# A change to a kernel

A Trainium2 kernel in Tile for eight cores. Each change is traced through the code before it is run; then its result is given, and at the end why.

## The inputs

From the reference program:

~~~python
kernel_name = 'mk_prb_d1_jaxref_r8_639fe7'
~~~

The reference program's inputs, by name, type and shape, before any split over the cores:

~~~text
L0_attn_x: bfloat16 [32, 256, 128]
L0_attn_W_el: bfloat16 [128, 24]
L0_attn_b_el: bfloat16 [24]
L0_attn_W_le: bfloat16 [24, 128]
L0_attn_b_le: bfloat16 [128]
L0_ffn_router_w: bfloat16 [8, 128]
L0_ffn_w1: bfloat16 [8, 512, 128]
L0_ffn_b1: bfloat16 [8, 512]
L0_ffn_w2: bfloat16 [8, 128, 512]
L0_ffn_b2: bfloat16 [8, 128]
~~~

## The kernel

This version passes the check below.

~~~python
import numpy as np
import ml_dtypes
import concourse.bass as bass
from concourse import mybir
from concourse.libnrt import (
    TRN2_NUM_CORES_PER_NODE,
    PhysicalAddress,
    get_dma_mask_from_physical,
    logical_to_physical_core_id,
)
F32 = mybir.dt.float32
BF16 = mybir.dt.bfloat16
ALU = mybir.AluOpType
ACTF = mybir.ActivationFunctionType
AX = mybir.AxisListType
ENG = mybir.EngineType
P = 128
NC = 8
E = 8
J = 8
CHUNKS = [(0, 4), (4, 2), (6, 2)]
LAG = 5
AHEAD = 4
OWN = 2
U = 3
C = 128
NODE = TRN2_NUM_CORES_PER_NODE
_A = np.array([[1, 1, 1, 0, 1, 1, 1, 0, 0, 0, 1, 1], [1, 1, 0, 1, 1, 1, 0, 0, 0, 1, 1, 0], [1, 0, 1, 1, 1, 0, 0, 0, 1, 1, 0, 1], [0, 1, 1, 1, 0, 0, 0, 1, 1, 0, 1, 1], [0, 0, 0, 0, 1, 1, 1, 1, 1, 1, 1, 1], [1, 1, 1, 1, 0, 0, 0, 0, 0, 0, 0, 0], [0, 0, 0, 0, 1, 1, 1, 1, 0, 0, 0, 0], [1, 1, 0, 0, 1, 1, 0, 0, 1, 1, 0, 0], [1, 0, 1, 0, 1, 0, 1, 0, 1, 0, 1, 0], [0, 1, 0, 1, 0, 1, 0, 1, 0, 1, 0, 1], [1, 0, 0, 1, 1, 0, 0, 1, 1, 0, 0, 1], [0, 1, 1, 0, 0, 1, 1, 0, 0, 1, 1, 0]], dtype=np.float32)
def input_shard_spec():
    return {"L0_attn_x": (("core_a", "core_b", "hbm"), None, None)}
def _const_f32():
    out = np.zeros((128, 117), np.float64)
    ka = np.abs(np.fft.fftfreq(128)).astype(np.float32).astype(np.float64) + 1e-8
    out[:, 0] = -0.5 * ka
    out[:, 1] = -0.1 * ka * ka
    out[:, 2] = np.pi - ka
    out[:, 3] = np.pi / 2 + ka
    lx = np.log(np.array([2.0, 4.0, 8.0, 16.0, 32.0]))
    n = 5.0
    den = n * np.sum(lx * lx) - np.sum(lx) ** 2
    out[:, 4:9] = -(n * lx - np.sum(lx)) / den
    out[:, 9:17] = np.arange(8)
    for g in range(4):
        out[g:96:4, 17 + g] = 1.0
    for j in range(8):
        out[j:64:8, 21 + j] = 1.0
    flat = np.arange(8)[None, :] * 128 + np.arange(128)[:, None]
    for i, size in enumerate((4, 16, 64, 256, 1024)):
        out[:, 29 + 8 * i : 37 + 8 * i] = (flat < size) / size
        out[:, 69 + 8 * i : 77 + 8 * i] = flat < size
    out[:8, 109:117] = np.eye(8)
    return out.astype(np.float32)
def _const_cas():
    k = np.arange(128)
    ang = 2 * np.pi * np.outer(k, k) / 128
    cas = np.cos(ang) + np.sin(ang)
    return np.concatenate([cas, cas - cas[:, 0:1]], axis=1).astype(np.float32)
def _const_bf16():
    out = np.zeros((128, 3, 128), np.float32)
    out[:, 0, :] = np.eye(128)
    H = np.concatenate([_A.T, np.eye(12, dtype=np.float32)], axis=1)
    for g in range(4):
        for jj in range(12):
            for i in range(20):
                out[i * 4 + g, 1, jj * 4 + g] = H[jj, i]
            for i in range(12):
                out[jj * 4 + g, 2, i * 4 + g] = 1.0
    return out.astype(ml_dtypes.bfloat16)
def kernel(tc, ins, outs):
    nc = tc.nc
    ins = {k: v[tuple(slice(None) for _ in v.shape)] for k, v in ins.items()}
    x = ins["L0_attn_x"]
    w_el, b_el = ins["L0_attn_W_el"], ins["L0_attn_b_el"]
    w_le, b_le = ins["L0_attn_W_le"], ins["L0_attn_b_le"]
    rw, w1, b1 = ins["L0_ffn_router_w"], ins["L0_ffn_w1"], ins["L0_ffn_b1"]
    w2, b2 = ins["L0_ffn_w2"], ins["L0_ffn_b2"]
    out = outs[0][:, :, :]
    cf_d = nc.inline_tensor(_const_f32(), "ecc_cf")
    cs_d = nc.inline_tensor(_const_cas(), "ecc_cas")
    cb_d = nc.inline_tensor(_const_bf16(), "ecc_cb")
    v = nc.vector
    a = nc.scalar
    import contextlib
    with contextlib.ExitStack() as st:
        const = st.enter_context(tc.tile_pool(name="const", bufs=1))
        work = st.enter_context(tc.tile_pool(name="work", bufs=1))
        hpool = st.enter_context(tc.tile_pool(name="hpool", bufs=12))
        xpool = st.enter_context(tc.tile_pool(name="xpool", bufs=4))
        dram = st.enter_context(tc.tile_pool(name="dram", bufs=1, space=bass.MemoryType.DRAM))
        ph = st.enter_context(tc.tile_pool(name="ph", bufs=4, space=bass.MemoryType.PSUM))
        py = st.enter_context(tc.tile_pool(name="py", bufs=2, space=bass.MemoryType.PSUM))
        pm = st.enter_context(tc.tile_pool(name="pm", bufs=2, space=bass.MemoryType.PSUM))
        st.enter_context(tc.manual_schedule(engines={ENG.PE, ENG.DVE, ENG.Activation, ENG.Pool, ENG.SP}))
        def misc(shape, dt):
            return pm.tile(shape, dt, tag="m", name="m")
        NS = (E - OWN) // 2
        xh = work.tile([8, C], BF16, name="xh")
        xhg = work.tile([8, NC, C], BF16, name="xhg")
        cf = const.tile([P, 117], F32, name="cf")
        cas = const.tile([P, 256], F32, name="cas")
        cb = const.tile([P, 3, P], BF16, name="cb")
        W1n = work.tile([P, OWN, 4, C], BF16, name="w1n")
        W2n = work.tile([P, OWN, 512], BF16, name="w2n")
        W1p = [work.tile([P, 4, C], BF16, name=f"w1p{e}") for e in range(OWN)]
        S1n = work.tile([P, NS, C], BF16, name="s1n")
        S1p = work.tile([P, NS, C], BF16, name="s1p")
        S2n = work.tile([P, NS, C], BF16, name="s2n")
        b1s = work.tile([P, NS], BF16, name="b1s")
        mine = work.tile([P, 2 * NS, P], BF16, name="mine")
        every = work.tile([P, NC, 2 * NS, P], BF16, name="every")
        w1v = w1.rearrange("e (p k) c -> p e k c", k=4)
        w2v = w2.rearrange("e c f -> c e f")
        b1b = const.tile([P, OWN, 4], BF16, name="b1b")
        rwT = const.tile([P, E], BF16, name="rwT")
        wel = const.tile([P, 24], BF16, name="wel")
        bel = const.tile([1, 24], BF16, name="bel")
        ble = const.tile([1, C], BF16, name="ble")
        wle = const.tile([P, C], BF16, name="wle")
        b2r = const.tile([P, C], BF16, name="b2r")
        x_core = x.flatten_outer_dims()
        GT = work.tile([P, P], BF16, name="GT")
        xa = work.tile([P, 4, C], BF16, name="xa")
        xb = work.tile([P, 2, 2, C], BF16, name="xb")
        xs = [xa[:], xb[:, 0], xb[:, 1]]
        xtile = lambda j: xa[:, j, :] if j < 4 else xb[:, (j - 4) // 2, j % 2, :]
        with nc.allow_non_contiguous_dma(reason="small strided loads"):
            a.dma_start(out=cb[:], in_=cb_d[:, :, :])
            nc.sync.dma_start(out=xa[:], in_=x_core[0:512, :].rearrange("(p j) c -> p j c", j=4))
            a.dma_start(out=W1n[:, 0], in_=w1v[:, 0])
            nc.sync.dma_start(out=xb[:], in_=x_core[512:1024, :].rearrange("(h p j) c -> p h j c", h=2, j=2))
            a.dma_start(out=W2n[:, 0], in_=w2v[:, 0])
            pid = nc.sync.partition_id()
            a.dma_start(out=b1b[:], in_=b1[0:OWN].rearrange("e (p k) -> p e k", k=4))
            a.dma_start(out=rwT[:], in_=rw.rearrange("e c -> c e"))
            e0 = pid // 4 * NS + OWN
            kb = pid % 4
            nc.sync.dma_start(
                out=S1n[:], in_=w1.rearrange("e (k p) c -> k p e c", k=4)[bass.ds(kb, 1), :, bass.ds(e0, NS), :].rearrange("k p e c -> (k p) e c")
            )
            nc.sync.dma_start(
                out=S2n[:], in_=w2.rearrange("e c (k f) -> k c e f", k=4)[bass.ds(kb, 1), :, bass.ds(e0, NS), :].rearrange("k c e f -> (k c) e f")
            )
            nc.sync.dma_start(
                out=b1s[:], in_=b1.rearrange("e (k p) -> k p e", k=4)[bass.ds(kb, 1), :, bass.ds(e0, NS)].rearrange("k p e -> (k p) e")
            )
            nc.sync.dma_start(out=W1n[:, 1:OWN], in_=w1v[:, 1:OWN])
            nc.sync.dma_start(out=W2n[:, 1:OWN], in_=w2v[:, 1:OWN])
            nc.sync.dma_start(out=cf[:], in_=cf_d[:, :])
            nc.sync.dma_start(out=cas[:], in_=cs_d[:, :])
            nc.gpsimd.dma_start(out=xh[:], in_=x_core[0:8, :])
            nc.gpsimd.dma_start(out=wel[:], in_=w_el[:, :])
            nc.gpsimd.dma_start(out=bel[:], in_=b_el.unsqueeze(0))
            nc.gpsimd.dma_start(out=ble[:], in_=b_le.unsqueeze(0))
            nc.gpsimd.memset(wle[:], 0.0)
            nc.gpsimd.memset(b2r[:], 0.0)
            nc.gpsimd.memset(GT[:], 0.0)
        ident = cb[:, 0, :]
        ones_f = const.tile([P, P], F32, name="ones_f")
        ones_b = const.tile([P, P], BF16, name="ones_b")
        epsT = const.tile([P, 1], F32, name="epsT")
        XN = work.tile([P, J, C], BF16, name="XN")
        v.memset(ones_b[:], 1.0)
        v.memset(epsT[:], 1e-5)
        v.memset(XN[:, :, 0:1], 1.0)
        v.memset(ones_f[:], 1.0)
        a.preload_act_table_set("natural_log_exp_and_others")
        warm = ph.tile([P, 512], F32, name="h", tag="h")
        for i in range(24):
            nc.tensor.matmul(warm[:, 0:128], lhsT=ones_b[:], rhs=ones_b[:], start=True, stop=True)
        STEP = 0.53
        clock = {"s": 0.0, "v": 0.5, "step": 0}
        done = set()
        def busy(t, k="v"):
            clock[k] = max(clock[k], clock["step"] * STEP) + t
        def pick(cs, cv, first=None):
            now = clock["step"] * STEP
            k = first if first and "G" not in done else "s" if max(clock["s"], now) + cs <= max(clock["v"], now) + cv else "v"
            busy(cs if k == "s" else cv, k)
            return k
        def copy(dst, src, k):
            if k == "s":
                a.copy(dst, src)
            else:
                v.tensor_copy(dst, src)
        W1T, W2T = {}, {}
        for e in range(OWN, E):
            g, i = (e - OWN) // NS, (e - OWN) % NS
            W1T[e], W2T[e] = every[:, 4 * g : 4 * g + 4, i, :], every[:, 4 * g : 4 * g + 4, NS + i, :]
        def shift_w(dst, src, eng):
            n = src.shape[1]
            eng.tensor_tensor(out=dst[:, :, 1:C], in0=src[:, :, 1:C], in1=src[:, :, 0:1].broadcast_to([P, n, C - 1]), op=ALU.subtract)
        def transposes(t, o, src, n=4):
            for k in range(n):
                nc.tensor.transpose(t[:, o + k, :], src(k), ident)
        def own_w(e, t):
            transposes(t, 4, lambda k: W2n[:, e, :].rearrange("c (p k) -> c k p", k=4)[:, k, :])
            transposes(t, 0, lambda k: W1p[e][:, k, :])
            wt = work.tile([P, 8, P], BF16, name=f"wt{e}")
            W1T[e], W2T[e] = wt[:, 0:4, :], wt[:, 4:8, :]
            return wt
        mv = work.tile([P, J, 2], F32, name="mv")
        rstd = work.tile([P, J], F32, name="rstd")
        xnTh = [work.tile([P, 512], BF16, name=f"xnT{h}") for h in range(2)]
        xTh = [work.tile([P, 512], BF16, name=f"xT{h}") for h in range(2)]
        xnT = [xnTh[0][:], xnTh[1][:, 0:256], xnTh[1][:, 256:512]]
        st6 = work.tile([P, J + 1, 6], F32, name="st6")
        mvh = work.tile([8, 2], F32, name="mvh")
        rh = work.tile([8, 1], F32, name="rh")
        s8 = work.tile([8, C], F32, name="s8")
        def raw_transpose(h):
            t = misc([P, 4, P], BF16)
            transposes(t, 0, lambda k: xtile(4 * h + k))
            return t
        def stats(js):
            for j in js:
                v.bn_stats(st6[:, j, :], xtile(j))
            for j in js:
                v.bn_aggr(mv[:, j, :], st6[:, j, :])
        def rs(dst, var, eps):
            a.activation(dst, var, ACTF.Ln, bias=eps, scale=1.0)
            a.activation(dst, dst, ACTF.Exp, scale=-0.5)
        def normalize(j):
            v.tensor_scalar(out=XN[:, j, 1:C], in0=xtile(j)[:, 1:C], scalar1=mv[:, j, 0:1],
                            scalar2=rstd[:, j : j + 1], op0=ALU.subtract, op1=ALU.mult)
        B = [P, J, E]
        rt = misc([P, 72], F32)
        flat = lambda t: t[:].rearrange("p j t -> p (j t)")
        tr = ph.tile([P, 4, P], BF16, name="h", tag="h")
        transposes(tr, 0, lambda k: xtile(k))
        a.copy(xTh[0][:], flat(tr))
        stats(range(4))
        shift_w(W1p[0], W1n[:, 0], v)
        v.tensor_copy(W1p[0][:, :, 0:1], b1b[:, 0, :].unsqueeze(2))
        rs(rstd[:, 0:4], mv[:, 0:4, 1], epsT[:])
        tr1 = ph.tile([P, 4, P], BF16, name="h", tag="h")
        transposes(tr1, 0, lambda k: xtile(4 + k))
        tw = ph.tile([P, 8, P], BF16, name="h", tag="h")
        wt0 = own_w(0, tw)
        a.copy(wt0[:], tw[:])
        for j in range(4):
            normalize(j)
        cols = tc.collective(replica_groups=[list(range(NC))], shared_outs=[xhg[:], every[:]], sems=2)
        cc = cols.__enter__()
        cc.remote_dma_broadcast_einops(xhg[:], xh[:], remote_sem=cc.sems[0], repeat="R p f -> S p R f")
        nc.gpsimd.tensor_copy(W1p[1][:, :, 0:1], b1b[:, 1, :].unsqueeze(2))
        nc.gpsimd.tensor_copy(S1p[:, :, 0:1], b1s[:].unsqueeze(2))
        shift_w(S1p, S1n, nc.gpsimd)
        shift_w(W1p[1], W1n[:, 1], nc.gpsimd)
        tn = misc([P, 4, P], BF16)
        transposes(tn, 0, lambda k: XN[:, k, :])
        ts = ph.tile([P, 2 * NS, P], BF16, name="h", tag="h")
        transposes(ts, NS, lambda k: S2n[:, k, :], NS)
        transposes(ts, 0, lambda k: S1p[:, k, :], NS)
        v.tensor_copy(xTh[1][:], flat(tr1))
        a.copy(xnTh[0][:], flat(tn))
        v.tensor_copy(mine[:], ts[:])
        cc.remote_dma_broadcast_einops(every[:], mine[:], remote_sem=cc.sems[1], repeat="R p b f -> S p R b f")
        cc.wait_inc(cc.sems[0], 16, acquire=[xhg[:]])
        cc.wait_inc(cc.sems[1], 16, acquire=[every[:]])
        cols.__exit__(None, None, None)
        nc.tensor.matmul(rt[:, 64:72], lhsT=ones_b[:], rhs=rwT[:], start=True, stop=True)
        for j in range(J):
            nc.tensor.matmul(rt[:, 8 * j : 8 * j + 8], lhsT=xTh[j // 4][:, (j % 4) * P : (j % 4) * P + P],
                             rhs=rwT[:], start=True, stop=True)
        tw1 = misc([P, 8, P], BF16)
        wt1 = own_w(1, tw1)
        stats((4, 5, 6, 7))
        rs(rstd[:, 4:8], mv[:, 4:8, 1], epsT[:])
        acc = work.tile([P, J, C], F32, name="acc")
        ob = [work.tile([P, n, C], BF16, name=f"ob{c}") for c, (_, n) in enumerate(CHUNKS)]
        G = work.tile(B, F32, name="G")
        gd = dram.tile([E, J * P], BF16, name="gd")
        gBh = [work.tile([P, E - U, 512], BF16, name=f"gB{h}") for h in range(2)]
        gB = [gBh[0][:], gBh[1][:, :, 0:256], gBh[1][:, :, 256:512]]
        Cm = work.tile([P, P], BF16, name="Cm")
        CWg = work.tile([P, 4, P], BF16, name="CWg")
        welf = const.tile([P, 24], F32, name="welf")
        corr = work.tile([P, 256], BF16, name="corr")
        wlg = const.tile([P, 4, C], BF16, name="wlg")
        b2g = const.tile([P, J, C], BF16, name="b2g")
        with nc.allow_non_contiguous_dma(reason="small strided loads"):
            nc.gpsimd.dma_start(out=wle[0:96, :], in_=w_le.unsqueeze(1).broadcast_to([24, 4, C]))
            nc.gpsimd.dma_start(out=b2r[0:64, :], in_=b2.unsqueeze(1).broadcast_to([E, 8, C]))
        nc.gpsimd.memset(CWg[:], 0.0)
        nc.gpsimd.tensor_copy(welf[:], wel[:])
        nc.gpsimd.tensor_tensor(out=wlg[:], in0=wle[:].unsqueeze(1).broadcast_to([P, 4, C]),
                                in1=cf[:, 17:21].unsqueeze(2).broadcast_to([P, 4, C]), op=ALU.mult)
        nc.gpsimd.tensor_tensor(out=b2g[:], in0=b2r[:].unsqueeze(1).broadcast_to([P, J, C]),
                                in1=cf[:, 21:29].unsqueeze(2).broadcast_to([P, J, C]), op=ALU.mult)
        def second_half():
            t = misc([P, 4, P], BF16)
            for j in range(4, 8):
                normalize(j)
                yield 0.23, 0
            yield 0, 1
            transposes(t, 0, lambda k: XN[:, 4 + k, :])
            yield 0, 1
            v.tensor_copy(xnTh[1][:], t[:].rearrange("p j t -> p (j t)"))
            done.add("xn1")
            yield 0.33, 0
        def router():
            L = work.tile(B, F32, name="L")
            S = work.tile([P, J], F32, name="S")
            T1 = work.tile(B, F32, name="T1")
            OH = work.tile(B, F32, name="OH")
            EX = work.tile(B, F32, name="EX")
            EX2 = work.tile(B, F32, name="EX2")
            Z = work.tile([P, J], F32, name="Z")
            M8 = work.tile(B, F32, name="M8")
            IX = work.tile(B, mybir.dt.uint16, name="IX")
            bj = lambda t: t.unsqueeze(1).broadcast_to(B)
            be = lambda t: t.unsqueeze(2).broadcast_to(B)
            v.tensor_tensor(out=T1[:], in0=bj(rt[:, 64:72]), in1=be(mv[:, :, 0]), op=ALU.mult)
            yield 0.14, 0
            v.tensor_tensor(out=L[:], in0=rt[:, 0:64].rearrange("p (j e) -> p j e", e=E), in1=T1[:], op=ALU.subtract)
            yield 0.14, 0
            for j in range(J):
                v.max(M8[:, j, :], L[:, j, :])
                if j % 2:
                    yield 0.15, 0
            v.tensor_tensor(out=T1[:], in0=L[:], in1=be(M8[:, :, 0]), op=ALU.subtract)
            yield 0.14, 0
            for j in range(J):
                v.max_index(IX[:, j, :], M8[:, j, :], L[:, j, :])
                if j == 1:
                    v.tensor_tensor(out=T1[:], in0=T1[:], in1=be(rstd[:]), op=ALU.mult)
                if j % 2:
                    yield 0.2, 0
            a.activation(EX[:], T1[:], ACTF.Exp)
            v.tensor_tensor(out=OH[:], in0=bj(cf[:, 9:17]), in1=be(IX[:, :, 0]), op=ALU.is_equal)
            yield 0.14, 0
            v.tensor_tensor(out=L[:], in0=bj(cf[:, 9:17]), in1=be(IX[:, :, 1]), op=ALU.is_equal)
            yield 0.14, 0
            v.tensor_tensor(out=OH[:], in0=OH[:], in1=L[:], op=ALU.add)
            yield 0.14, 1
            v.tensor_tensor(out=EX2[:], in0=EX[:], in1=OH[:], op=ALU.mult)
            yield 0.14, 0
            v.tensor_reduce(out=Z[:], in_=EX[:], axis=AX.X, op=ALU.add)
            yield 0.14, 0
            v.tensor_reduce(out=S[:], in_=EX2[:], axis=AX.X, op=ALU.add)
            yield 0.14, 0
            v.scalar_tensor_tensor(out=S[:], in0=Z[:], scalar=1e-9, in1=S[:], op0=ALU.mult, op1=ALU.add)
            yield 0.1, 0
            v.reciprocal(S[:], S[:])
            yield 0.12, 0
            gb = work.tile([P, E, J], BF16, name="gb")
            v.tensor_tensor(out=gb[:].rearrange("p e j -> p j e"), in0=EX2[:], in1=be(S[:]), op=ALU.mult)
            yield 0.14, 0
            v.tensor_tensor(out=G[:], in0=EX2[:], in1=be(S[:]), op=ALU.mult)
            done.add("G")
            yield 0.14, 2
            t2 = misc([64, P], BF16)
            nc.tensor.transpose(t2[:], gb[:].rearrange("p e j -> p (e j)"), ident)
            yield 0, 1
            v.tensor_copy(GT[0:64, :], t2[:])
            nc.sync.dma_start(out=gd[:].rearrange("e (j p) -> (e j) p", j=J), in_=GT[0:64, :])
            for e0, e1 in ((U, U + 1), (U + 1, E)):
                for h in range(2):
                    nc.sync.dma_start(out=gBh[h][:, e0 - U : e1 - U, :],
                                      in_=gd[e0:e1, h * 512 : h * 512 + 512].unsqueeze(0).broadcast_to([P, e1 - e0, 512]))
            done.add("gB")
            yield 0.13, 0
        def fractal():
            D5 = [P, 5, 8]
            b5 = lambda t: t.unsqueeze(1).broadcast_to(D5)
            sT = work.tile([P, 8], F32, name="sT")
            pr = work.tile(D5, F32, name="pr")
            mean = work.tile([P, 5], F32, name="mean")
            ly = work.tile([P, 5], F32, name="ly")
            D = work.tile([P, 1], F32, name="D")
            wd = work.tile([P, 1], F32, name="wd")
            ar = work.tile([P, 2], F32, name="ar")
            v.bn_stats(st6[0:8, J, :], xhg[:, 0, :])
            v.bn_aggr(mvh[:], st6[0:8, J, :])
            yield 0.3, 2
            rs(rh[:], mvh[:, 1:2], epsT[0:8, :])
            yield 0, 2
            v.tensor_scalar(out=s8[:], in0=xhg[:, 0, :], scalar1=mvh[:, 0:1], scalar2=rh[:], op0=ALU.subtract, op1=ALU.mult)
            yield 0.26, 3
            t = misc([P, 512], F32)
            nc.tensor.matmul(t[:, 0:8], lhsT=s8[:], rhs=cf[0:8, 109:117], start=True, stop=True)
            yield 0, 1
            v.tensor_copy(sT[:], t[:, 0:8])
            yield 0.07, 0
            v.tensor_tensor(out=pr[:], in0=b5(sT[:]), in1=cf[:, 29:69].rearrange("p (i r) -> p i r", r=8), op=ALU.mult)
            yield 0.11, 3
            nc.tensor.matmul(t[:, 64:104], lhsT=ones_f[:], rhs=pr[:].rearrange("p i r -> p (i r)"), start=True, stop=True)
            yield 0, 1
            v.tensor_reduce(out=mean[:], in_=t[:, 64:104].rearrange("p (i r) -> p i r", r=8), axis=AX.X, op=ALU.add)
            yield 0.11, 0
            v.tensor_tensor(out=pr[:], in0=b5(sT[:]), in1=mean[:].unsqueeze(2).broadcast_to(D5), op=ALU.is_gt)
            yield 0.11, 0
            v.tensor_tensor(out=pr[:], in0=pr[:], in1=cf[:, 69:109].rearrange("p (i r) -> p i r", r=8), op=ALU.mult)
            yield 0.11, 3
            nc.tensor.matmul(t[:, 128:168], lhsT=ones_f[:], rhs=pr[:].rearrange("p i r -> p (i r)"), start=True, stop=True)
            yield 0, 1
            v.tensor_reduce(out=ly[:], in_=t[:, 128:168].rearrange("p (i r) -> p i r", r=8), axis=AX.X, op=ALU.add)
            yield 0.11, 0
            v.tensor_scalar_max(ly[:], ly[:], 1.0)
            yield 0.07, 3
            a.activation(ly[:], ly[:], ACTF.Ln)
            yield 0, 2
            v.tensor_tensor(out=ly[:], in0=ly[:], in1=cf[:, 4:9], op=ALU.mult)
            v.tensor_reduce(out=D[:], in_=ly[:], axis=AX.X, op=ALU.add)
            v.tensor_scalar(out=D[:], in0=D[:], scalar1=1.0, scalar2=2.0, op0=ALU.max, op1=ALU.min)
            v.tensor_scalar(out=wd[:], in0=D[:], scalar1=0.2, scalar2=1.0, op0=ALU.mult, op1=ALU.add)
            v.scalar_tensor_tensor(out=ar[:], in0=cf[:, 0:2], scalar=D[:], in1=cf[:, 2:4], op0=ALU.mult, op1=ALU.add)
            v.tensor_tensor(out=wd[:], in0=wd[:], in1=D[:], op=ALU.mult)
            v.tensor_scalar(out=ar[:], in0=ar[:], scalar1=wd[:], scalar2=None, op0=ALU.subtract)
            yield 0.7, 3
            a.activation(ar[:], ar[:], ACTF.Sin)
            busy(1.4, "s")
            nc.tensor.matmul(t[:, 256:280], lhsT=cas[:, 0:128], rhs=welf[:], start=True, stop=True)
            yield 0, 4
            f = work.tile([P, 1], F32, name="f")
            v.tensor_tensor(out=f[:], in0=ar[:, 0:1], in1=ar[:, 1:2], op=ALU.mult)
            vv = work.tile([P, 24], F32, name="vv")
            v.tensor_scalar(out=vv[:], in0=t[:, 256:280], scalar1=f[:], scalar2=1.0 / 128, op0=ALU.mult, op1=ALU.mult)
            cs = work.tile([P, P], F32, name="cs")
            v.tensor_scalar(out=cs[:], in0=cas[:, 0:128], scalar1=f[:], scalar2=1.0 / 128, op0=ALU.mult, op1=ALU.mult)
            yield 0.5, 3
            t4 = misc([P, 160], F32)
            nc.tensor.matmul(t4[:, 128:152], lhsT=cas[:, 128:256], rhs=vv[:], start=True, stop=False)
            nc.tensor.matmul(t4[:, 128:152], lhsT=ident[0:1, :], rhs=bel[:], start=False, stop=True)
            nc.tensor.matmul(t4[:, 0:128], lhsT=cas[:, 128:256], rhs=cs[:], start=True, stop=False)
            nc.tensor.matmul(t4[:, 0:128], lhsT=ident[0:1, :], rhs=ble[:], start=False, stop=True)
            yield 0, 1
            for g in range(4):
                v.tensor_copy(CWg[:, g, g:96:4], t4[:, 128:152])
            v.tensor_copy(Cm[:], t4[:, 0:128])
            yield 0.55, 2
            t = misc([P, 512], F32)
            parts = [xnTh[g // 2][:, (g % 2) * 256 : (g % 2) * 256 + 256] for g in range(4)]
            for g in range(4):
                nc.tensor.matmul(t[:, 0:256], lhsT=CWg[:, g, :], rhs=parts[g], start=(g == 0), stop=(g == 3))
            yield 0, 1
            bits = work.tile([P, 256], BF16, name="bits")
            v.tensor_scalar(out=bits[:], in0=t[:, 0:256], scalar1=0.0, scalar2=None, op0=ALU.is_gt)
            yield 0.33, 2
            nc.tensor.matmul(t[:, 256:512], lhsT=cb[:, 1, :], rhs=bits[:], start=True, stop=True)
            yield 0, 1
            syn = work.tile([P, 256], BF16, name="syn")
            v.tensor_scalar(out=syn[:], in0=t[:, 256:512], scalar1=0.5, scalar2=None, op0=ALU.is_gt)
            yield 0.33, 2
            t3 = misc([P, 256], F32)
            nc.tensor.matmul(t3[:], lhsT=cb[:, 2, :], rhs=syn[:], start=True, stop=True)
            yield 0, 1
            fix = work.tile([P, 256], BF16, name="fix")
            v.scalar_tensor_tensor(out=fix[:], in0=t3[:], scalar=3.5, in1=syn[:], op0=ALU.is_le, op1=ALU.mult)
            v.tensor_tensor(out=corr[:], in0=bits[:], in1=fix[:], op=ALU.not_equal)
            done.add("corr")
            yield 0.2, 0
        streams = {"router": [router(), 0], "xn1": [second_half(), 0], "fractal": [fractal(), 0]}
        def advance(name):
            d = next(streams[name][0], None)
            if d is None:
                del streams[name]
            else:
                busy(1.4 * d[0])
                streams[name][1] = clock["step"] + d[1]
        def pump():
            clock["v"] = max(clock["v"], clock["step"] * STEP)
            first = True
            while True:
                ran = False
                for name in list(streams):
                    if streams[name][1] <= clock["step"] and (first or clock["v"] < (clock["step"] + 1) * STEP):
                        advance(name)
                        ran = True
                first = False
                if not ran:
                    break
        def need(what, name):
            while what not in done:
                advance(name)
        yacc, opened = {}, set()
        def acc_mm(c, q, lhsT, rhs, last=False):
            nc.tensor.matmul(yacc[c][:, q, :], lhsT=lhsT, rhs=rhs, start=c not in opened, stop=last, skip_group_check=True)
            opened.add(c)
        def base(c):
            j0, n = CHUNKS[c]
            for q in range(n):
                j = j0 + q
                acc_mm(c, q, xnT[c][:, q * P : q * P + P], Cm[:])
                acc_mm(c, q, corr[:, (j % 2) * P : (j % 2) * P + P], wlg[:, j // 2, :])
                acc_mm(c, q, GT[:], b2g[:, j, :])
        def gated(e, c):
            if e < U:
                return xnT[c]
            need("gB", "router")
            w = CHUNKS[c][1] * P
            xg = xpool.tile([P, 512], BF16, name="xg", tag="xg")
            v.tensor_tensor(out=xg[:, 0:w], in0=xnT[c], in1=gB[c][:, e - U, :], op=ALU.mult)
            busy(0.34 * w / 512)
            return xg
        def ffn1(e, c, u, xin):
            w = CHUNKS[c][1] * P
            pk = 512 // w
            t = ph.tile([P, 512], F32, name="h", tag="h")
            for i in range(pk):
                nc.tensor.matmul(t[:, i * w : i * w + w], lhsT=W1T[e][:, u * pk + i, :], rhs=xin[:, 0:w], start=True, stop=True)
            hs = hpool.tile([P, 512], BF16, name="hs", tag="hs")
            if pick(0.48, 0.6, "s") == "s":
                a.activation(hs[:], t[:], ACTF.Relu)
            else:
                v.tensor_scalar_max(hs[:], t[:], 0.0)
            return hs
        def ffn2(e, c, q, hs, y, last):
            w = CHUNKS[c][1] * P
            pk = 512 // w
            for k in range(4):
                o = (k % pk) * w + q * P
                lhsT, rhs = hs[k // pk][:, o : o + P], W2T[e][:, k, :]
                if y is None:
                    acc_mm(c, q, lhsT, rhs, last and k == 3)
                else:
                    nc.tensor.matmul(y[:, q, :], lhsT=lhsT, rhs=rhs, start=(k == 0), stop=(k == 3))
        def gate(e, c, y):
            need("G", "router")
            j0, n = CHUNKS[c]
            for q in range(n):
                j = j0 + q
                in1 = xs[c][:, q, :] if e == 0 else acc[:, j, :]
                v.scalar_tensor_tensor(out=acc[:, j, :], in0=y[:, q, :], scalar=G[:, j, e : e + 1], in1=in1,
                                       op0=ALU.mult, op1=ALU.add)
                busy(0.26)
        def finish_chunk(c):
            j0, n = CHUNKS[c]
            v.tensor_tensor(out=ob[c][:], in0=yacc[c][:], in1=acc[:, j0 : j0 + n, :], op=ALU.add)
        blocks = [(e, c) for c in range(3) for e in range(OWN)] + [(e, c) for e in range(OWN, U) for c in range(3)]
        blocks += [(e, c) for e in range(U, E) for c in (0, 1)]
        blocks += [(e, 2) for e in range(U, E)]
        units = [(e, c, u) for e, c in blocks for u in range(CHUNKS[c][1])]
        start = {b: units.index((*b, 0)) for b in blocks}
        xin, hs, y = {}, {}, {}
        for s in range(len(units) + LAG):
            clock["step"] = s
            if s + AHEAD < len(units):
                e, c, u = units[s + AHEAD]
                if u == 0 or s == 0:
                    xin[e, c] = gated(e, c)
            if s == 1:
                v.tensor_copy(wt1[:], tw1[:])
            if s < len(units):
                e, c, u = units[s]
                if c:
                    need("xn1", "xn1")
                if (e, c) not in xin:
                    xin[e, c] = gated(e, c)
                hs[e, c, u] = ffn1(e, c, u, xin[e, c])
            if s >= LAG:
                e, c, q = units[s - LAG]
                n = CHUNKS[c][1]
                if q == 0:
                    if e < U:
                        y[c] = py.tile([P, n, C], F32, name="y", tag="y")
                    elif e == U:
                        yacc[c] = py.tile([P, n, C], F32, name="y", tag="y")
                        y[c] = None
                        if c == 2:
                            base(2)
                    if c < 2 and e == E - 1:
                        need("corr", "fractal")
                        base(c)
                ffn2(e, c, q, [hs[e, c, u] for u in range(n)], y[c], e == E - 1)
                if q == n - 1:
                    if y[c] is not None:
                        gate(e, c, y[c])
                    if e == E - 1:
                        finish_chunk(c)
            pump()
        out_core = out.flatten_outer_dims().rearrange("(r t) c -> r t c", r=NC)
        rx = [work.tile([P, NC - 1, n, C], BF16, name=f"rx{c}") for c, (_, n) in enumerate(CHUNKS)]
        with tc.collective(replica_groups=[list(range(NC))], shared_outs=[t[:] for t in rx], sems=len(CHUNKS)) as cc:
            for c, (j0, n) in enumerate(CHUNKS):
                dst = out_core[:, j0 * P : (j0 + n) * P, :].rearrange("r (p j) c -> p r j c", j=n)
                for arm in tc.SwitchCoreId([ENG.Pool, ENG.SP], n=4 * NODE):
                    lg = arm.logical
                    rank = lg % NC
                    chip0 = lg - rank
                    phys = [logical_to_physical_core_id(chip0 % NODE + r, arm.node_id_4 & 1, trn_type="TRN2") for r in range(NC)]
                    if rank != 0:
                        pa = PhysicalAddress.from_phys(phys[0])
                        mask = get_dma_mask_from_physical(phys[rank], phys[0])
                        cc.remote_dma(rx[c][:, rank - 1, :, :], ob[c][:], remote_sem=cc.sems[c],
                                      pid=pa.pnc, routing_id=pa.rid, dma_engine_mask=mask)
                    else:
                        if c == 0:
                            cc.wait_entry_barrier(synchronizes=[])
                        m = sum(bin(get_dma_mask_from_physical(phys[r], phys[0])).count("1") for r in range(1, NC))
                        nc.sync.dma_start(out=dst[:, 0], in_=ob[c][:])
                        cc.wait_inc(cc.sems[c], m, acquire=[rx[c][:]])
                        nc.sync.dma_start(out=dst[:, 1:NC], in_=rx[c][:])
~~~

## The check

Each version is built for the chip and then run in the instruction-level simulator with its race detector on. The run must end, and the outputs must be finite and agree with the reference within bounds. A version can fail by a data race, a semaphore race, a deadlock, NaN or inf, wrong values, a read of memory that it has not written, or a refusal by the build. The simulator fills memory that was never written with NaN and refuses most reads of bytes that still belong to an earlier tile. Tile gives a tile its slot at its first write; tiles of one tag take their slots in the order in which the code first writes them, while other ready work may be reordered; a deadlock over slots is found when the kernel is built. The race detector takes semaphore waits and drains, with what follows from them, as order. Queue order serves between TensorE's matmuls and transposes, except in the row-tile case below; on another engine it does not order a compute instruction's write after an earlier compute instruction's read, whatever the distance. It also counts as data races, when nothing orders them, two engines on one PSUM bank and 32-partition quadrant, reads included; two matmuls from different row tiles of one tiling mode into one bank and quadrant; and two Pool instructions in which different Q7 cores both read or both write the same 16 partitions, the cores being counted from each operand's start partition. A wait on an engine's compute instruction covers its earlier compute instructions. Most reads of SBUF or PSUM bytes last written under another tensor's name are refused, padding included.

## Change 1, to the kernel above

~~~diff
--- before.py
+++ after.py
@@ -124,27 +124,28 @@
         xs = [xa[:], xb[:, 0], xb[:, 1]]
         xtile = lambda j: xa[:, j, :] if j < 4 else xb[:, (j - 4) // 2, j % 2, :]
         with nc.allow_non_contiguous_dma(reason="small strided loads"):
+            a.preload_act_table_set("natural_log_exp_and_others")
+            nc.sync.dma_start(out=xa[:], in_=x_core[0:512, :].rearrange("(p j) c -> p j c", j=4))
             a.dma_start(out=cb[:], in_=cb_d[:, :, :])
-            nc.sync.dma_start(out=xa[:], in_=x_core[0:512, :].rearrange("(p j) c -> p j c", j=4))
+            nc.sync.dma_start(out=xb[:], in_=x_core[512:1024, :].rearrange("(h p j) c -> p h j c", h=2, j=2))
             a.dma_start(out=W1n[:, 0], in_=w1v[:, 0])
-            nc.sync.dma_start(out=xb[:], in_=x_core[512:1024, :].rearrange("(h p j) c -> p h j c", h=2, j=2))
             a.dma_start(out=W2n[:, 0], in_=w2v[:, 0])
+            a.dma_start(out=b1b[:], in_=b1[0:OWN].rearrange("e (p k) -> p e k", k=4))
+            a.dma_start(out=W1n[:, 1:OWN], in_=w1v[:, 1:OWN])
+            a.dma_start(out=W2n[:, 1:OWN], in_=w2v[:, 1:OWN])
             pid = nc.sync.partition_id()
-            a.dma_start(out=b1b[:], in_=b1[0:OWN].rearrange("e (p k) -> p e k", k=4))
-            a.dma_start(out=rwT[:], in_=rw.rearrange("e c -> c e"))
             e0 = pid // 4 * NS + OWN
             kb = pid % 4
             nc.sync.dma_start(
                 out=S1n[:], in_=w1.rearrange("e (k p) c -> k p e c", k=4)[bass.ds(kb, 1), :, bass.ds(e0, NS), :].rearrange("k p e c -> (k p) e c")
             )
             nc.sync.dma_start(
+                out=b1s[:], in_=b1.rearrange("e (k p) -> k p e", k=4)[bass.ds(kb, 1), :, bass.ds(e0, NS)].rearrange("k p e -> (k p) e")
+            )
+            nc.sync.dma_start(
                 out=S2n[:], in_=w2.rearrange("e c (k f) -> k c e f", k=4)[bass.ds(kb, 1), :, bass.ds(e0, NS), :].rearrange("k c e f -> (k c) e f")
             )
-            nc.sync.dma_start(
-                out=b1s[:], in_=b1.rearrange("e (k p) -> k p e", k=4)[bass.ds(kb, 1), :, bass.ds(e0, NS)].rearrange("k p e -> (k p) e")
-            )
-            nc.sync.dma_start(out=W1n[:, 1:OWN], in_=w1v[:, 1:OWN])
-            nc.sync.dma_start(out=W2n[:, 1:OWN], in_=w2v[:, 1:OWN])
+            nc.sync.dma_start(out=rwT[:], in_=rw.rearrange("e c -> c e"))
             nc.sync.dma_start(out=cf[:], in_=cf_d[:, :])
             nc.sync.dma_start(out=cas[:], in_=cs_d[:, :])
             nc.gpsimd.dma_start(out=xh[:], in_=x_core[0:8, :])
@@ -163,10 +164,11 @@
         v.memset(epsT[:], 1e-5)
         v.memset(XN[:, :, 0:1], 1.0)
         v.memset(ones_f[:], 1.0)
-        a.preload_act_table_set("natural_log_exp_and_others")
         warm = ph.tile([P, 512], F32, name="h", tag="h")
-        for i in range(24):
-            nc.tensor.matmul(warm[:, 0:128], lhsT=ones_b[:], rhs=ones_b[:], start=True, stop=True)
+        def keep_warm(n):
+            for i in range(n):
+                nc.tensor.matmul(warm[:, 0:128], lhsT=ones_b[:], rhs=ones_b[:], start=True, stop=True)
+        keep_warm(18)
         STEP = 0.53
         clock = {"s": 0.0, "v": 0.5, "step": 0}
         done = set()
@@ -223,9 +225,9 @@
             v.tensor_scalar(out=XN[:, j, 1:C], in0=xtile(j)[:, 1:C], scalar1=mv[:, j, 0:1],
                             scalar2=rstd[:, j : j + 1], op0=ALU.subtract, op1=ALU.mult)
         B = [P, J, E]
-        rt = misc([P, 72], F32)
+        rt = py.tile([P, 72], F32, name="rt", tag="y")
         flat = lambda t: t[:].rearrange("p j t -> p (j t)")
-        tr = ph.tile([P, 4, P], BF16, name="h", tag="h")
+        tr = misc([P, 4, P], BF16)
         transposes(tr, 0, lambda k: xtile(k))
         a.copy(xTh[0][:], flat(tr))
         stats(range(4))
@@ -234,6 +236,7 @@
         rs(rstd[:, 0:4], mv[:, 0:4, 1], epsT[:])
         tr1 = ph.tile([P, 4, P], BF16, name="h", tag="h")
         transposes(tr1, 0, lambda k: xtile(4 + k))
+        keep_warm(12)
         tw = ph.tile([P, 8, P], BF16, name="h", tag="h")
         wt0 = own_w(0, tw)
         a.copy(wt0[:], tw[:])
@@ -243,29 +246,32 @@
         cc = cols.__enter__()
         cc.remote_dma_broadcast_einops(xhg[:], xh[:], remote_sem=cc.sems[0], repeat="R p f -> S p R f")
         nc.gpsimd.tensor_copy(W1p[1][:, :, 0:1], b1b[:, 1, :].unsqueeze(2))
+        shift_w(W1p[1], W1n[:, 1], nc.gpsimd)
+        shift_w(S1p, S1n, nc.gpsimd)
         nc.gpsimd.tensor_copy(S1p[:, :, 0:1], b1s[:].unsqueeze(2))
-        shift_w(S1p, S1n, nc.gpsimd)
-        shift_w(W1p[1], W1n[:, 1], nc.gpsimd)
+        keep_warm(10)
         tn = misc([P, 4, P], BF16)
         transposes(tn, 0, lambda k: XN[:, k, :])
-        ts = ph.tile([P, 2 * NS, P], BF16, name="h", tag="h")
-        transposes(ts, NS, lambda k: S2n[:, k, :], NS)
-        transposes(ts, 0, lambda k: S1p[:, k, :], NS)
+        v.tensor_copy(xnTh[0][:], flat(tn))
+        tw1 = ph.tile([P, 8, P], BF16, name="h", tag="h")
+        wt1 = own_w(1, tw1)
         v.tensor_copy(xTh[1][:], flat(tr1))
-        a.copy(xnTh[0][:], flat(tn))
-        v.tensor_copy(mine[:], ts[:])
-        cc.remote_dma_broadcast_einops(every[:], mine[:], remote_sem=cc.sems[1], repeat="R p b f -> S p R b f")
-        cc.wait_inc(cc.sems[0], 16, acquire=[xhg[:]])
-        cc.wait_inc(cc.sems[1], 16, acquire=[every[:]])
-        cols.__exit__(None, None, None)
-        nc.tensor.matmul(rt[:, 64:72], lhsT=ones_b[:], rhs=rwT[:], start=True, stop=True)
-        for j in range(J):
-            nc.tensor.matmul(rt[:, 8 * j : 8 * j + 8], lhsT=xTh[j // 4][:, (j % 4) * P : (j % 4) * P + P],
-                             rhs=rwT[:], start=True, stop=True)
-        tw1 = misc([P, 8, P], BF16)
-        wt1 = own_w(1, tw1)
         stats((4, 5, 6, 7))
         rs(rstd[:, 4:8], mv[:, 4:8, 1], epsT[:])
+        def share_weights():
+            ts = misc([P, 2 * NS, P], BF16)
+            transposes(ts, 0, lambda k: S1p[:, k, :], NS)
+            transposes(ts, NS, lambda k: S2n[:, k, :], NS)
+            v.tensor_copy(mine[:], ts[:])
+            cc.remote_dma_broadcast_einops(every[:], mine[:], remote_sem=cc.sems[1], repeat="R p b f -> S p R b f")
+            cc.wait_inc(cc.sems[0], 16, acquire=[xhg[:]])
+            cc.wait_inc(cc.sems[1], 16, acquire=[every[:]])
+            cols.__exit__(None, None, None)
+        def logits():
+            nc.tensor.matmul(rt[:, 64:72], lhsT=ones_b[:], rhs=rwT[:], start=True, stop=True)
+            for j in range(J):
+                nc.tensor.matmul(rt[:, 8 * j : 8 * j + 8], lhsT=xTh[j // 4][:, (j % 4) * P : (j % 4) * P + P],
+                                 rhs=rwT[:], start=True, stop=True)
         acc = work.tile([P, J, C], F32, name="acc")
         ob = [work.tile([P, n, C], BF16, name=f"ob{c}") for c, (_, n) in enumerate(CHUNKS)]
         G = work.tile(B, F32, name="G")
@@ -278,15 +284,16 @@
         corr = work.tile([P, 256], BF16, name="corr")
         wlg = const.tile([P, 4, C], BF16, name="wlg")
         b2g = const.tile([P, J, C], BF16, name="b2g")
-        with nc.allow_non_contiguous_dma(reason="small strided loads"):
-            nc.gpsimd.dma_start(out=wle[0:96, :], in_=w_le.unsqueeze(1).broadcast_to([24, 4, C]))
-            nc.gpsimd.dma_start(out=b2r[0:64, :], in_=b2.unsqueeze(1).broadcast_to([E, 8, C]))
-        nc.gpsimd.memset(CWg[:], 0.0)
-        nc.gpsimd.tensor_copy(welf[:], wel[:])
-        nc.gpsimd.tensor_tensor(out=wlg[:], in0=wle[:].unsqueeze(1).broadcast_to([P, 4, C]),
-                                in1=cf[:, 17:21].unsqueeze(2).broadcast_to([P, 4, C]), op=ALU.mult)
-        nc.gpsimd.tensor_tensor(out=b2g[:], in0=b2r[:].unsqueeze(1).broadcast_to([P, J, C]),
-                                in1=cf[:, 21:29].unsqueeze(2).broadcast_to([P, J, C]), op=ALU.mult)
+        def correction_weights():
+            with nc.allow_non_contiguous_dma(reason="small strided loads"):
+                nc.gpsimd.dma_start(out=wle[0:96, :], in_=w_le.unsqueeze(1).broadcast_to([24, 4, C]))
+                nc.gpsimd.dma_start(out=b2r[0:64, :], in_=b2.unsqueeze(1).broadcast_to([E, 8, C]))
+            nc.gpsimd.memset(CWg[:], 0.0)
+            nc.gpsimd.tensor_copy(welf[:], wel[:])
+            nc.gpsimd.tensor_tensor(out=wlg[:], in0=wle[:].unsqueeze(1).broadcast_to([P, 4, C]),
+                                    in1=cf[:, 17:21].unsqueeze(2).broadcast_to([P, 4, C]), op=ALU.mult)
+            nc.gpsimd.tensor_tensor(out=b2g[:], in0=b2r[:].unsqueeze(1).broadcast_to([P, J, C]),
+                                    in1=cf[:, 21:29].unsqueeze(2).broadcast_to([P, J, C]), op=ALU.mult)
         def second_half():
             t = misc([P, 4, P], BF16)
             for j in range(4, 8):
@@ -348,7 +355,7 @@
             yield 0.14, 0
             v.tensor_tensor(out=G[:], in0=EX2[:], in1=be(S[:]), op=ALU.mult)
             done.add("G")
-            yield 0.14, 2
+            yield 0.14, 4
             t2 = misc([64, P], BF16)
             nc.tensor.transpose(t2[:], gb[:].rearrange("p e j -> p (e j)"), ident)
             yield 0, 1
@@ -370,6 +377,7 @@
             D = work.tile([P, 1], F32, name="D")
             wd = work.tile([P, 1], F32, name="wd")
             ar = work.tile([P, 2], F32, name="ar")
+            yield 0, 4
             v.bn_stats(st6[0:8, J, :], xhg[:, 0, :])
             v.bn_aggr(mvh[:], st6[0:8, J, :])
             yield 0.3, 2
@@ -456,7 +464,7 @@
             if d is None:
                 del streams[name]
             else:
-                busy(1.4 * d[0])
+                busy(1.5 * d[0])
                 streams[name][1] = clock["step"] + d[1]
         def pump():
             clock["v"] = max(clock["v"], clock["step"] * STEP)
@@ -539,8 +547,12 @@
                 e, c, u = units[s + AHEAD]
                 if u == 0 or s == 0:
                     xin[e, c] = gated(e, c)
-            if s == 1:
-                v.tensor_copy(wt1[:], tw1[:])
+            if s == 0:
+                logits()
+                a.copy(wt1[:], tw1[:])
+            if s == 3:
+                share_weights()
+                correction_weights()
             if s < len(units):
                 e, c, u = units[s]
                 if c:
~~~

### Trace

1. The hunks in order.
 - Loads: the table preload moves to the front of ACT. `b1s` goes ahead of `S2n`, the `W1n[:, 1:OWN]` and `W2n[:, 1:OWN]` loads go from SP to ACT, and `rwT` goes from ACT to SP.
 - `keep_warm(n)` replaces the 24 warm-up matmuls with 18 + 12 + 10 into `warm` (tag h).
 - `rt` moves from tag m to tag y, and `tr` from h to m.
 - Pool: `W1p[1]` is built before `S1p`, and the shift of `S1p` precedes its bias column.
 - `tw1` moves from m to h, `ts` from h to m. `share_weights`, `logits` and `correction_weights` become functions called at s = 3, s = 0 and s = 3.
 - `wt1` is copied by ACT at s = 0, formerly by DVE at s = 1. `xnTh[0]` is copied by DVE.
 - Generator delays: router 2 to 4 before `t2`, fractal gains `yield 0, 4`, busy factor 1.5.

2. Loads. Every destination keeps its own tile and its pieces stay disjoint: `W1n[:, 0]` and `W1n[:, 1:2]` do not overlap. `rwT` is a strided load of 128 x 8 two-byte elements, about 1024 descriptors over 16 engines, inside `allow_non_contiguous_dma`. That is far below the 65,535 per engine which the Trainium skill's DMA page gives for SP and ACT queues. `pid` is still obtained before `e0` and `kb`. Readers wait on each tile's own DMA, so queue choice carries no correctness.

3. Tag h, 4 slots. First writes in code order are `warm`, `tr1`, `tw`, `tw1`, then the ffn1 tiles. The last `keep_warm(10)` precedes the first write of `tw1`, so `warm` has no accessor after that. At s = 0, ffn1 writes a fifth tile and needs a free slot, such as that of `warm`, which is done. At s = 1 it needs another, such as that of `tr1`, whose reader `v.tensor_copy(xTh[1][:], flat(tr1))` is before the loop. There is also `tw`, read by `a.copy(wt0[:], tw[:])` before the loop. And there is `tw1`, read by `a.copy(wt1[:], tw1[:])` at s = 0 ahead of ffn1. No release lies behind a waiting writer. `tw1` is 8 x 128 x 2 = 2048 bytes, one bank.

4. Tag y, 2 slots. `rt` is first written by `logits()` at s = 0, 288 bytes of one bank. The first `y` comes at s = 5 in the second slot. The second `y`, block (1, 0), comes at s = 9 and needs a free slot. Is `rt` still held? Its readers are the first two router advances. At s = 0 the first pass of `pump` advances router once; `clock["v"]` goes from 0.5 to 0.71, then the normalize takes it past 0.53, ending that step. At s = 1 the unconditional first pass gives the second advance, which writes `L`. So `rt` is free after s = 1. Block (0, 0) also ends at s = 8 with `gate`. The two long-lived `yacc` tiles begin only after that, when `rt` is long gone.

5. Does the router read `rt` before it is written? `logits()` stands ahead of ffn1 and `pump` at s = 0, and no `need` on the router precedes it: `gated` at s = 0 handles units[4] = (1, 0, 0), where e < U returns at once. Its operands `xTh[0]`, `xTh[1]` and `rwT` have writers earlier in the code. The `start=True` matmuls on different columns of the bank never accumulate afterwards, so clearing the bank's bits, as the Trainium skill's PSUM page describes, loses no data.

6. Tag m, 2 slots. `tr` ends with `a.copy`, `tn` with the DVE copy, both before the loop. In the loop: `ts` lives only inside `share_weights` at s = 3. The tile of `second_half` lives from its transposes to the copy, forced complete by `need("xn1", "xn1")` at s = 8. Fractal holds one tile at a time: `t` is last read by `vv` before `t4`, which is read before the second `t`, which is read by `syn` before `t3`. Can three be live at once? Fractal first writes `t` no earlier than step 4 + 2 + 2 + 3 = 11, after both `ts` and the xn1 tile have ended. Router's `t2` needs `G` plus four steps. Router work up to `G` is over 2 units times 1.5, about six steps, so `t2` is far from s = 3. At s = 3 only `ts` is live, one tile. Later it is fractal plus `t2`, two tiles.

7. Does fractal read `xhg` before the wait? The wait is now in `share_weights()` at s = 3. At s = 0 `pump` advances fractal only to `yield 0, 4`, setting its next step to 4. `v.bn_stats(st6[0:8, J, :], xhg[:, 0, :])` is therefore written at s = 4 or later, after `cc.wait_inc(cc.sems[0], 16, acquire=[xhg[:]])`. The only forced advance, `need("corr", "fractal")`, is at e = E - 1. This closes by one step, with the schedule fixed in Python.

8. Is `every` read before its wait? `W1T[2]` is first used for e = 2, and sixteen units come before it, so s = 16. `xnT[c]` prefetches do not touch it. `mine` is written by one copy from `ts` holding S1 in 0..2 and S2 in 3..5, as `W1T` and `W2T` index. Both semaphores keep one 16-wait each; the waits keep their order.

9. Cross-engine cycles. Pool runs the broadcast of `xh`, then `W1p[1]` and `S1p` from DMA-fed inputs, waiting on no compute. PE waits on Pool at `own_w(1, tw1)`. DVE copies `xnTh[0]` after PE's `tn`, then `xTh[1]`, then stats. ACT's second `rs` waits on DVE, and its `wt1` copy waits on PE. PE's `logits` waits on DVE's `xTh[1]`. At s = 3 Pool waits on DVE's `mine`, which waits on PE's `ts`. PE's preceding ffn1 tiles for s = 0..2 read only `wt0` and `xnTh[0]`, and do not wait for `mine`. No loop forms.

10. `wt1` is complete at s = 0 and first used by e = 1 at s = 4. `wlg`, `b2g`, `welf` and `CWg` are written at s = 3. `welf` is first read by fractal well after s = 11, `CWg` later, and `wlg` and `b2g` in `base`, at the last expert of chunk 0. Code order therefore has each write before its read.

11. Pool operands. The reordered Pool instructions all start at partition 0 on 128 partitions, so each Q7 core keeps its own 16. `S1p` column 0 and columns 1..127 are disjoint, so swapping their order does not change values. None touches PSUM; `ts`, `tw1` and `rt` are read by ACT or DVE only. ACT and DVE copy bf16 PSUM out into SBUF, which is legal.

12. Router and fractal delays only move instructions. `need("gB", "router")` at s = 20 and `need("corr", "fractal")` force completion before use, and `GT` is written before `gB` is marked.

13. Weighing: the riskiest new access is the read of `xhg` with its wait moved into the loop, closed by `yield 0, 4` against `if s == 3`. The slot moves are closed by the live ranges above. No fault was found, so a pass is forecast.

Verdict before the run: it passes the check (chance of passing: 88 in 100).

### Result

The version passed the check.

## Why change 1 passed

A near version read memory that it had not written, or went out of bounds:

~~~text
concourse.bass_interp.WorkerFailure: Worker process crashed during simulation: 5 (exit code 1), 6 (exit code 1), 8 (exit code 1)
Worker 5 raised RuntimeError: Attempt to read data for sbuf tensor xhg_120 (id: 7) accessed memory that's uninitialized
(The other workers' errors are in this exception's `raised`, and on stderr.)
~~~

From that version to this one:

~~~diff
--- before.py
+++ after.py
@@ -378,4 +378,5 @@
             wd = work.tile([P, 1], F32, name="wd")
             ar = work.tile([P, 2], F32, name="ar")
+            yield 0, 4
             v.bn_stats(st6[0:8, J, :], xhg[:, 0, :])
             v.bn_aggr(mvh[:], st6[0:8, J, :])
~~~

The riskiest point is the first read of `xhg`. The change moves `cc.wait_inc(cc.sems[0], 16, acquire=[xhg[:]])` into `share_weights()`, which is called under `if s == 3:`. The deciding rule is a settled fact about the tools: the call, as used here, only declares a count, and of this core's reads and writes of the acquired buffer only those that come later in the code wait for it.

`pump()` ends every step, and its first pass advances each stream whose step is due. Fractal's due step begins at 0. Without the added `yield 0, 4`, the s = 0 pass would therefore trace `v.bn_stats(st6[0:8, J, :], xhg[:, 0, :])`, three steps ahead of the declaration, with nothing making it wait for the peers' pushes.

The near version differs by exactly that line, and its message names the result: worker 5 read `xhg_120` as uninitialized. Workers 6 and 8 crashed as well, but their errors are not printed.

With the line, the s = 0 advance stops at the yield and sets the due step to 0 + 4 = 4. `share_weights()` runs at s = 3, ahead of that step's `pump()`, so the read at s = 4 or later follows the declaration by one step. The only forced advance of fractal, `need("corr", "fractal")`, comes far later, at `e == E - 1`. The old kernel declared the count before the loop, so the first read was covered there.

On a chip. No chip run of this version is shown, and a pass in the simulator leaves that open.

The trace in hindsight. Step 7 decided it, and its cause is the real one. Two side counts are false.

Step 4: "0.71, then the normalize takes it past 0.53". The value 0.5 + 1.5 × 0.14 = 0.71 already exceeds 0.53; the normalize raises it to 1.055. The router still gets one advance at s = 0, so the finding on `rt` stands.

Step 6: "over 2 units times 1.5, about six steps". The router's yields before `G` add up to 3.02; times 1.5 is 4.53, about 8.5 steps of 0.53 before xn1's share. `need("G", "router")` forces it by s = 8. `t2` still comes long after s = 3.

The pass settles that this build found no slot deadlock and that the simulated run had no race.

To carry over. When a `cc.wait_inc` is moved into a scheduled loop, compare the step at which it is declared with the earliest step at which any generator reads the acquired buffer, since accesses of that buffer earlier in the code do not wait for the count.
